# A change to a kernel

A Trainium2 kernel in raw Bass. Each change is traced through the code before it is run; then its result is given, and at the end why.

## The inputs

From the reference program:

~~~python
kernel_name = 'mk_recurrent_d2_jaxref_r8_99eb28'
~~~

The reference program's inputs, by name, type and shape:

~~~text
L0_attn_x: float32 [1, 2048, 128]
L0_attn_w_qkv: float32 [128, 384]
L0_attn_w_out: float32 [128, 128]
L0_attn_b_out: float32 [128]
L0_attn_gamma: float32 [128]
L0_attn_beta: float32 [128]
L0_ffn_attention_mask: float32 [4, 1, 512, 512]
L0_ffn_position_ids: int32 [4, 512]
L0_ffn_router_w: float32 [128, 1]
L0_ffn_router_b: float32 [1]
L0_ffn_wq: float32 [128, 128]
L0_ffn_wk: float32 [128, 128]
L0_ffn_wv: float32 [128, 128]
L0_ffn_wo: float32 [128, 128]
L0_ffn_w1: float32 [128, 512]
L0_ffn_w2: float32 [512, 128]
L0_ffn_ln1: float32 [128]
L0_ffn_ln2: float32 [128]
L1_attn_W_Q: float32 [16, 128, 64]
L1_attn_W_K: float32 [16, 128, 64]
L1_attn_W_V: float32 [16, 128, 64]
L1_attn_W_O: float32 [16, 64, 128]
L1_attn_b_Q: float32 [16, 64]
L1_attn_b_K: float32 [16, 64]
L1_attn_b_V: float32 [16, 64]
L1_attn_b_O: float32 [128]
L1_ffn_w_gate: int32 [384, 128]
L1_ffn_w_up: int32 [384, 128]
L1_ffn_w_down: int32 [128, 384]
~~~

## The kernel

This version passes the check below. Parts that the changes do not touch are left out, as marked.

~~~python
from contextlib import ExitStack
import math
import numpy as np
import concourse.bass as bass
from concourse import mybir
F32 = mybir.dt.float32
F32R = mybir.dt.float32r
BF16 = mybir.dt.bfloat16
I32 = mybir.dt.int32
ALU = mybir.AluOpType
ACT = mybir.ActivationFunctionType
AX_X = mybir.AxisListType.X
P = 128
S = 2048
D = 128
T = S // P
C = 512
NC = S // C
TC = C // P
H = 16
# ... lines 21 to 30 left out
SEL = S // 8 - 1
SLOTS = SEL + 1
NS = SLOTS // P
SELS = [P, SEL - P]
# ... lines 35 to 42 left out
NEG = -1e30
EXP_MAX = 80.0
class Chain:
    def __init__(self, engine, semaphore):
        self.engine, self.semaphore, self.steps = engine, semaphore, 0
    def __call__(self, instruction):
        instruction.then_inc(self.semaphore, 1)
        self.steps += 1
        self.engine.wait_ge(self.semaphore, self.steps)
def rsqrt_refine(link, nc, out, root, square, work):
    link(nc.vector.reciprocal(out, root))
    link(nc.vector.tensor_tensor(work, out, out, ALU.mult))
    link(nc.vector.tensor_tensor(work, work, square, ALU.mult))
    link(nc.vector.tensor_scalar(work, work, -0.5, 1.5, ALU.mult, ALU.add))
    link(nc.vector.tensor_tensor(out, out, work, ALU.mult))
class Shared:
    pass
def prepare(nc, a, sh):
    with ExitStack() as ctx:
        def sb(name, shape, dt=F32):
            return ctx.enter_context(nc.sbuf_tensor(name, shape, dt))
        def sem(name):
            return ctx.enter_context(nc.semaphore(name))
        wqkv = sb("wqkv", [P, 3 * D])
        w_parts = sb("w_parts", [P, 3, D])
        stats = sb("stats", [P, T, 6])
        moments = sb("moments", [P, T, 2])
        var_eps = sb("var_eps", [P, T])
        root = sb("root", [P, T])
# ... lines 72 to 83 stand in the diff
        ident_zero = sem("ident_zero")
        ident_done = sem("ident_done")
        var_done = sem("var_done")
        root_done = sem("root_done")
        norm_step = sem("norm_step")
        normed = sem("normed")
        turned = sem("turned")
        turned_out = sem("turned_out")
        projected = sem("projected")
        high_done = sem("high_done")
        low_done = sem("low_done")
        v_projected = sem("v_projected")
# ... lines 96 to 106 stand in the diff
            for c in range(NC):
# ... lines 108 to 115 stand in the diff
            sp.dma_start(pos_last[:, :], pos_dram[MP - 1:MP].partition_broadcast(P)).then_inc(router_loaded, 16)
            for m in range(2):
                for n in range(PARTS):
                    sp.wait_ge([high_done, low_done][n], NC * (m + 1))
                    to = sh.q_dram[:, n, :] if m == 0 else sh.k_dram[:, n, :, :]
                    sp.dma_start(to, parts[:, m, n, :].bitcast(F32)).then_inc(parts_stored, 16)
            sp.wait_ge(parts_stored, 16 * 2 * PARTS)
        @block.gpsimd
        def _(pool):
            nc.gpsimd.memset(sh.ident[:, :], 0.0).then_inc(ident_zero, 1)
            nc.gpsimd.memset(sh.ones[:, :], 1.0).then_inc(cs_done, 1)
            pool.wait_ge(ident_zero, 1)
            nc.gpsimd.affine_select(out=sh.ident[:, :], in_=sh.ident[:, :], compare_op=ALU.not_equal, fill=1.0,
                                    base=0, pattern=[[-1, P]], channel_multiplier=1).then_inc(ident_done, 1)
            pool.wait_ge(w_loaded, 16)
            for m in range(3):
# ... lines 132 to 137 stand in the diff
            for t in range(T):
                if t % TC == 0:
                    dve.wait_ge(x_loaded[t // TC], 16)
                stat = nc.vector.bn_stats(stats[:, t, :], sh.x[:, t, :])
# ... lines 142 to 145 left out
            nc.vector.tensor_scalar(var_eps[:, :], moments[:, :, 1], LN_EPS, None, ALU.add).then_inc(var_done, 1)
            dve.wait_ge(root_done, 1)
            rsqrt_refine(link, nc, rstd[:, :], root[:, :], var_eps[:, :], newton[:, :])
            for t in range(T):
                nc.vector.tensor_scalar(sh.xa[:, t, 0:D], sh.x[:, t, :], moments[:, t, 0:1], rstd[:, t:t + 1],
                                        ALU.subtract, ALU.mult).then_inc(normed, 1)
            dve.wait_ge(router_loaded, 64)
# ... lines 153 to 174 stand in the diff
            nc.scalar.activation(root[:, :], var_eps[:, :], ACT.Sqrt).then_inc(root_done, 1)
# ... lines 176 to 186 stand in the diff
            for t in range(T):
                pe.wait_ge(normed, t + 1)
                last = nc.tensor.transpose(bank[t // TC][:, (t % TC) * P:(t % TC + 1) * P], sh.xa[:, t, 0:D],
                                           sh.ident[:, :])
                if t % TC == TC - 1:
                    last.then_inc(turned, 1)
            pe.wait_ge(w_parted, 3)
# ... lines 194 to 211 stand in the diff
        q_parts = sh.q_dram[head].rearrange("j n s -> (j n) s")
        queue.dma_start(q_rows[h * ROWS0:(h + 1) * ROWS0, :].bitcast(F32),
                        q_parts.unsqueeze(0).to_broadcast([PARTS, PARTS * HD0, S])).then_inc(loaded, 16)
    k_parts = sh.k_dram[group * GH:(group + 1) * GH].rearrange("h n j s -> (h n j) s")
    queue.dma_start(k_rows[:, :].bitcast(F32),
                    k_parts.unsqueeze(1).to_broadcast([GH * PARTS * HD0, PARTS, S])).then_inc(loaded, 16)
def join_moments(nc, sh, src, t0, tiles):
    for t in range(t0, t0 + tiles):
        last = nc.vector.bn_stats(sh.stats[:, t, :], src[:, t, 0:D])
    return last
def join_variance(nc, link, sh, n, at, var_done):
    for t in range(at.start, at.stop):
        last = nc.vector.bn_aggr(sh.moments[:, n, t, :], sh.stats[:, t, :])
    link(last)
    nc.vector.tensor_scalar(sh.var_eps[:, n, at], sh.moments[:, n, at, 1], LN_EPS, None, ALU.add).then_inc(var_done, 1)
def join_refine(nc, link, sh, n, at, scaled):
    rsqrt_refine(link, nc, sh.rstd[:, n, at], sh.root[:, n, at], sh.var_eps[:, n, at], sh.newton[:, at])
    return nc.vector.scalar_tensor_tensor(out=sh.shift[:, n, at], in0=sh.moments[:, n, at, 0], scalar=-1.0,
                                          in1=sh.rstd[:, n, at], op0=ALU.mult, op1=ALU.mult).then_inc(scaled, 1)
def join_result(nc, link, sh, c, x_done):
    at = slice(c * TC, (c + 1) * TC)
    for t in range(c * TC, (c + 1) * TC):
        last = nc.gpsimd.tensor_scalar(sh.xa[:, t, 0:D], sh.xa[:, t, 0:D], sh.rstd[:, 0, t:t + 1],
                                       sh.shift[:, 0, t:t + 1], ALU.mult, ALU.add)
    link(last)
    link(nc.gpsimd.tensor_tensor(sh.xa[:, at, 0:D], sh.xa[:, at, 0:D], sh.g[:, at, :], ALU.mult))
    nc.gpsimd.tensor_tensor(sh.x[:, at, :], sh.x[:, at, :], sh.xa[:, at, 0:D], ALU.add).then_inc(x_done, 1)
def join_normal(nc, sh, c, normed):
    for t in range(c * TC, (c + 1) * TC):
        last = nc.gpsimd.tensor_scalar(sh.xa[:, t, 0:D], sh.x[:, t, :], sh.rstd[:, 1, t:t + 1],
                                       sh.shift[:, 1, t:t + 1], ALU.mult, ALU.add)
    last.then_inc(normed, 1)
def join_sum(nc, sh, c, mixed):
    at = slice(c * TC, (c + 1) * TC)
    return nc.vector.tensor_tensor(sh.xa[:, at, 0:D], mixed.rearrange("p (t d) -> p t d", d=D), sh.xa[:, at, 0:D], ALU.add)
def divide_turn(nc, dve, sh, turn, out_bank, den_step, steps, out_done):
# ... lines 248 to 250 left out
    nc.vector.tensor_scalar(sh.den[:, :, :], view[:, :, :, HD0], KERN_EPS * math.sqrt(HD0), None, ALU.add)\
# ... lines 252 to 255 left out
    nc.vector.tensor_tensor(heads.rearrange("p t (h j) -> p t h j", j=HD0), view[:, :, :, 0:HD0],
                            sh.den[:, :, :].unsqueeze(3).to_broadcast([P, TC, GH, HD0]), ALU.mult).then_inc(out_done, 1)
def attention0(nc, a, sh):
    with ExitStack() as ctx:
        def sb(name, shape, dt=F32):
            return ctx.enter_context(nc.sbuf_tensor(name, shape, dt))
        def sem(name):
            return ctx.enter_context(nc.semaphore(name))
# ... lines 264 to 296 left out
        normed = sem("o0_normed")
        bank = sh.bank
# ... lines 299 to 307 left out
        SPARE = [s for s in range(STEPS)
                 if s % T == DIVIDE and s >= T or s in AFTER and AFTER[s][1] in DVE_FULL or s < G * T and s % T == 12]
        ON_ACT = [2 * s + 1 for s in SPARE]
# ... lines 311 to 316 left out
        def _(sp):
            load_rows(sp, sh, 2, q_rows[2], k_rows[2], rows_loaded[2])
            load_rows(sp, sh, 3, q_rows[3], k_rows[3], rows_loaded[3])
            sp.dma_start(sh.w_out[:, :], a["L0_attn_w_out"]).then_inc(sh.join_loaded, 16)
            for n, name in enumerate(("b_out", "gamma", "beta")):
                sp.dma_start(sh.rows[:, n, :], a["L0_attn_" + name].partition_broadcast(P)).then_inc(sh.join_loaded, 16)
# ... lines 323 to 325 left out
            sp.dma_start(sh.w_int[:, 2, :], a["L1_ffn_w_down"]).then_inc(sh.join_loaded, 16)
# ... lines 327 to 416 left out
        def _(act):
            def copy_out(turn):
# ... lines 419 to 421 left out
                nc.scalar.copy(sh.o_sb[:, :], out_bank[turn % 2]).then_inc(out_copied, 1)
            def copy_rows(c):
# ... lines 424 to 426 left out
                nc.scalar.copy(oT[:, :], out_bank[1]).then_inc(oT_done, 1)
# ... lines 428 to 450 left out
        def _(dve):
            link = Chain(dve, join_step)
            def join(c, after):
# ... lines 454 to 457 left out
                elif after in STATS:
                    part = STATS.index(after)
                    dve.wait_ge(summed, c + 1)
                    join_moments(nc, sh, sh.xa, c * TC + 2 * part, 2).then_inc(stats_done, 1)
# ... lines 462 to 477 left out
            for s in range(STEPS):
# ... lines 479 to 481 left out
                for m in range(2):
                    n = 2 * s + m
                    if n not in ON_ACT:
# ... lines 485 to 494 left out
def routed0(nc, a, sh):
    with ExitStack() as ctx:
        def sb(name, shape, dt=F32):
            return ctx.enter_context(nc.sbuf_tensor(name, shape, dt))
        def sem(name):
            return ctx.enter_context(nc.semaphore(name))
# ... lines 501 to 503 left out
        INV_FREQ = [float(f) for f in np.float32(1.0) / np.float32(10000.0) ** (
            np.arange(0, HD0, 2, dtype=np.float32) / np.float32(HD0))]
        mask = sb("mask", [P, MT, MP])
        w_att = sh.w_heads[:, 1, 0:H // 2, :].rearrange("p h d -> p (h d)").rearrange("p (m d) -> p m d", d=D)
# ... lines 508 to 520 stand in the diff
        onehot = sb("onehot", [P, T, SLOTS])
        onehotT = sb("onehotT", [P, NS, S])
        row_last = sb("row_last", [P, SLOTS])
        mask_cols = sh.w_heads[:, 2, :, :].rearrange("p h d -> p (h d)").rearrange("p (c s) -> p c s", s=SLOTS)
        mask_sel = sb("mask_sel", [P, NS, SLOTS])
# ... lines 526 to 532 left out
        newton = sb("newton_sel", [P, 2, NS])
        hn = sb("hn", [P, NS, D])
        hnT = sb("hnT", [P, SLOTS])
        rope = sb("rope", [P, 2, 2 * H, HALF])
        qk = sb("qk", [P, NS, 2 * H, 2, HALF])
# ... lines 538 to 548 stand in the diff
            .rearrange("p (n k q) -> p n k q", k=NS, q=SLOTS)
        RING = T * P // (NS * SLOTS)
        top = sb("top", [P, H, NS])
        total = sb("total", [P, NS, H])
        o = sb("o_sel", [P, NS, D])
        oT = sb("oT", [P, SLOTS])
        x1 = sb("x1_sel", [P, NS, D])
        gate = mask_cols[:, 0:FT, :].rearrange("p c s -> p (c s)")
        proc = sb("proc", [P, NS, D])
        mask_loaded = sem("mask_loaded")
        att_loaded = sem("att_loaded")
# ... lines 560 to 569 stand in the diff
        gathered = sem("gathered")
        tail_summed = sem("tail_summed")
        tails_added = sem("tails_added")
        clamped = sem("clamped")
        placed = sem("placed")
# ... lines 575 to 606 left out
        bank = sh.bank
        weight = sh.xa[:, :, D]
        mask_dram = a["L0_ffn_attention_mask"][0, 0]
        block = ctx.enter_context(nc.Block())
        @block.sync
        def _(sp):
            sp.dma_start(mask[:, :, :], mask_dram.rearrange("(t p) c -> p t c", p=P)).then_inc(mask_loaded, 16)
            for n, name in enumerate(("wq", "wk", "wv", "wo")):
                sp.dma_start(w_att[:, n, :], a["L0_ffn_" + name]).then_inc(att_loaded, 16)
            sp.dma_start(ln_b[:, 0, :], a["L0_ffn_ln1"].partition_broadcast(P)).then_inc(att_loaded, 16)
            sp.dma_start(ln_b[:, 1, :], a["L0_ffn_ln2"].partition_broadcast(P)).then_inc(att_loaded, 16)
            load_rows(sp, sh, 0, sh.q_rows[0], sh.k_rows[0], sh.rows_loaded[0])
            sp.dma_start(w1, a["L0_ffn_w1"]).then_inc(mlp_loaded, 16)
            sp.dma_start(w2, a["L0_ffn_w2"].rearrange("(t p) d -> p t d", p=P)).then_inc(mlp_loaded, 16)
            load_rows(sp, sh, 1, sh.q_rows[1], sh.k_rows[1], sh.rows_loaded[1])
# ... lines 622 to 637 stand in the diff
            nc.gpsimd.affine_select(out=head_rows[:, :], in_=head_rows[:, :], compare_op=ALU.is_ge, fill=0.0,
                                    base=HD0 - 1, pattern=[[HD0, H]], channel_multiplier=-1)\
                .then_inc(consts_set, 1)
            nc.gpsimd.memset(sh.v_cols[:, :, :, HD0 + 1:VW], 0.0)
            nc.gpsimd.memset(sh.v_cols[:, :, :, HD0:HD0 + 1], 1.0)
# ... lines 643 to 649 stand in the diff
            nc.gpsimd.tensor_tensor(tails[:, 0, :], tails[:, 0, :], tails[:, 2, :], ALU.add).then_inc(tails_added, 1)
# ... lines 651 to 676 stand in the diff
            nc.vector.scalar_tensor_tensor(out=keep[:, :], in0=rank[:, :], scalar=float(SEL), in1=weight,
                                           op0=ALU.is_equal, op1=ALU.mult, accum_out=thr_part[:, :])\
                .then_inc(thr_ready, 1)
            dve.wait_ge(gathered, 1)
            link(nc.vector.tensor_copy(xs[:, :, :], sh.psum[:, 4:4 + NS, 0:D + 2]))
            def rms_squares(n, src):
                for s in range(NS):
                    last = nc.vector.tensor_tensor_reduce(out=hn[:, s, :], in0=src[:, s, 0:D], in1=src[:, s, 0:D],
                                                          scale=1.0, scalar=0.0, op0=ALU.mult, op1=ALU.add,
                                                          accum_out=square[:, n, s:s + 1])
                link(last)
                nc.vector.tensor_scalar(square[:, n, :], square[:, n, :], 1.0 / D, RMS_EPS, ALU.mult, ALU.add)\
                    .then_inc(square_ready, 1)
            def rms_scale(n, src):
                dve.wait_ge(root_done, n + 1)
                rsqrt_refine(link, nc, rms[:, n, :], root[:, n, :], square[:, n, :], newton[:, n, :])
                for s in range(NS):
                    nc.vector.scalar_tensor_tensor(out=hn[:, s, :], in0=src[:, s, 0:D], scalar=rms[:, n, s:s + 1],
                                                   in1=ln_b[:, n, :], op0=ALU.mult, op1=ALU.mult)\
                        .then_inc(hn_done, 1)
            def take_turned(n, turn_bank):
                dve.wait_ge(hn_turned, n + 1)
                nc.vector.tensor_copy(hnT[:, :], turn_bank[:, 0:SLOTS]).then_inc(hnT_done, 1)
            rms_squares(0, xs)
            for s in range(NS):
                last = nc.vector.tensor_scalar(angle[:, s, :], freq[:, :], xs[:, s, D + 1:D + 2], None, ALU.mult)
            link(last)
            dve.wait_ge(att_loaded, 96)
            rms_scale(0, xs)
            dve.wait_ge(tail_summed, 1)
            dve.wait_ge(thr_spread, 1)
            link(nc.vector.tensor_scalar(keep[:, :], weight, bank[7][:, 0:1], None, ALU.is_le))
            nc.vector.scalar_tensor_tensor(out=row_last[:, :], in0=bank[7][:, SLOTS:2 * SLOTS],
                                           scalar=sh.ident[:, P - 1:P], in1=onehot[:, MT - 1, :],
                                           op0=ALU.mult, op1=ALU.add).then_inc(clamped, 1)
            take_turned(0, bank[6])
            link(nc.vector.tensor_scalar(turns[:, :, :], angle[:, :, :], 1.0 / (2.0 * math.pi), ROUND,
                                         ALU.mult, ALU.add))
            link(nc.vector.tensor_scalar(turns[:, :, :], turns[:, :, :], ROUND, None, ALU.subtract))
            for part in TWO_PI:
                link(nc.vector.scalar_tensor_tensor(out=angle[:, :, :], in0=turns[:, :, :], scalar=-part,
                                                    in1=angle[:, :, :], op0=ALU.mult, op1=ALU.add))
            link(nc.vector.tensor_scalar(trig[:, :, 0, :], angle[:, :, :], math.pi / 2, None, ALU.add))
            link(nc.vector.tensor_scalar(turns[:, :, :], trig[:, :, 0, :], 3.1415925, None, ALU.is_gt))
            link(nc.vector.scalar_tensor_tensor(out=trig[:, :, 1, :], in0=turns[:, :, :], scalar=-2.0 * math.pi,
                                                in1=trig[:, :, 0, :], op0=ALU.mult, op1=ALU.add))
# ... lines 723 to 726 left out
            for s in range(NS):
                dve.wait_ge(qkv_done, s + 1)
                both = bank[4 + s][:, 0:2 * D].rearrange("p (h two j) -> p h two j", two=2, j=HALF)
                sine = trig[:, s, 0:1, :].to_broadcast([P, 2 * H, HALF])
                cosine = trig[:, s, 1:2, :].to_broadcast([P, 2 * H, HALF])
                for half, op in ((0, ALU.subtract), (1, ALU.add)):
                    nc.vector.tensor_tensor(rope[:, 0, :, :], both[:, :, half, :], cosine, ALU.mult)
# ... lines 734 to 739 stand in the diff
                if h == T - MT:
                    dve.wait_ge(mask_taken, 1)
                    link(nc.vector.tensor_copy(mask_sel[:, :, :], bank[7].rearrange("p (s k) -> p s k", s=NS)))
                nc.vector.tensor_scalar(qT[:, (h + MT) % T, :], bank[6][:, 0:SLOTS], head_rows[:, h:h + 1], None,
                                        ALU.mult).then_inc(qkT_done, 1)
            def mask_scores(h):
                dve.wait_ge(scored, h + 1)
                for s in range(NS):
                    last = nc.vector.tensor_tensor_reduce(
                        out=prob[:, h, s, :], in0=bank[h % 2][:, s * SLOTS:s * SLOTS + SEL],
                        in1=mask_sel[:, s, 0:SEL], scale=1.0, scalar=-3.0e38, op0=ALU.add, op1=ALU.max,
                        accum_out=top[:, h, s:s + 1])
                link(last)
                nc.vector.tensor_scalar(top[:, h, :], top[:, h, :], -1.0, None, ALU.mult).then_inc(masked, 1)
# ... lines 754 to 759 left out
            for h in range(H + 2):
                if h < H:
# ... lines 762 to 765 left out
            dve.wait_ge(weighted, H)
            nc.vector.tensor_tensor(o[:, :, :].rearrange("p s (h j) -> p s h j", j=HD0),
                                    bank[4][:, 0:NS * D].rearrange("p (s h j) -> p s h j", s=NS, j=HD0),
                                    total[:, :, :].unsqueeze(3).to_broadcast([P, NS, H, HD0]), ALU.mult)\
                .then_inc(o_done, 1)
            dve.wait_ge(o_turned, 1)
            nc.vector.tensor_copy(oT[:, :], bank[5][:, 0:SLOTS]).then_inc(oT_done, 1)
            dve.wait_ge(mixed, 1)
            link(nc.vector.tensor_tensor(x1[:, :, :], bank[6][:, 0:NS * D].rearrange("p (s d) -> p s d", s=NS),
                                         xs[:, :, 0:D], ALU.add))
# ... lines 776 to 784 left out
            for c in range(NC):
                dve.wait_ge(scattered, c + 1)
                for j in range(TC):
                    t = c * TC + j
                    last = nc.vector.scalar_tensor_tensor(out=sh.g[:, t, :], in0=sh.xa[:, t, 0:D],
                                                          scalar=keep[:, t:t + 1], in1=bank[c][:, j * P:(j + 1) * P],
                                                          op0=ALU.mult, op1=ALU.add)
                last.then_inc(combined, 1)
        @block.scalar
        def _(act):
            def take_placed(s, chunks):
                for c in chunks:
                    act.wait_ge(placed, s * NC + c + 1)
                    nc.scalar.copy(onehotT[:, s, c * C:(c + 1) * C], bank[c]).then_inc(placed_out, 1)
            act.wait_ge(square_ready, 1)
            nc.scalar.activation(root[:, 0, :], square[:, 0, :], ACT.Sqrt).then_inc(root_done, 1)
            take_placed(0, range(NC))
            nc.scalar.activation(idle[:, :], sh.ones[:, 0:1], ACT.Sin)
# ... lines 803 to 805 left out
            take_placed(1, range(2, NC))
            for n in range(2):
                act.wait_ge(cols_taken, n + 1)
                nc.scalar.copy(mask_cols[:, 2 * n:2 * n + 2, :], bank[n].rearrange("p (c s) -> p c s", c=2))\
                    .then_inc(cols_out, 1)
            for h in range(H):
                act.wait_ge(masked, h + 1)
                for s in range(NS):
                    last = nc.scalar.activation(prob[:, h, s, :], prob[:, h, s, :], ACT.Exp, bias=top[:, h, s:s + 1],
                                                accum_out=total[:, s, h:h + 1])
# ... lines 816 to 819 left out
            nc.scalar.activation(gate[:, :], sh.psum[:, 0:2, :].rearrange("p b c -> p (b c)"), ACT.Gelu_apprx_tanh)\
                .then_inc(gated, 1)
            for c in range(NC):
                act.wait_ge(combined, c + 1)
# ... lines 824 to 842 stand in the diff
                    last = nc.tensor.matmul(bank[4 + s][:, 0:D + 2], onehot[:, t, s * P:(s + 1) * P], sh.xa[:, t, :],
                                            start=(t == 0), stop=(t == T - 1))
            last.then_inc(gathered, 1)
            pe.wait_ge(tails_added, 1)
            nc.tensor.matmul(bank[7][:, SLOTS:2 * SLOTS], sh.ones[:, :], tails[:, 0, :], start=True, stop=True)\
                .then_inc(tail_summed, 1)
            pe.wait_ge(thr_ready, 1)
            nc.tensor.matmul(bank[7][:, 0:1], sh.ones[:, :], thr_part[:, :], start=True, stop=True)\
                .then_inc(thr_spread, 1)
            def place(s, chunks):
                for c in chunks:
                    if s:
                        pe.wait_ge(placed_out, (s - 1) * NC + c + 1)
                    for j in range(TC):
                        t = c * TC + j
                        last = nc.tensor.transpose(bank[c][:, j * P:(j + 1) * P], onehot[:, t, s * P:(s + 1) * P],
                                                   sh.ident[:, :])
                    last.then_inc(placed, 1)
            def turn_hn(n, turn_bank):
                for s in range(NS):
                    pe.wait_ge(hn_done, n * NS + s + 1)
                    last = nc.tensor.transpose(turn_bank[:, s * P:(s + 1) * P], hn[:, s, :], sh.ident[:, :])
                last.then_inc(hn_turned, 1)
                pe.wait_ge(hnT_done, n + 1)
            place(0, range(NC))
# ... lines 868 to 872 left out
            place(1, range(2, NC))
            pe.wait_ge(mask_loaded, 16)
            pe.wait_ge(clamped, 1)
            pe.wait_ge(placed_out, NC + 2)
            def rows(r):
                return row_last[:, :] if r == MT - 1 else onehot[:, r, :]
            def mask_columns(c):
                for r in range(MT):
                    last = nc.tensor.matmul(bank[c // 2][:, (c % 2) * SLOTS:(c % 2 + 1) * SLOTS],
# ... lines 882 to 965 left out
def between(nc, a, sh):
    with ExitStack() as ctx:
        def sb(name, shape, dt=F32):
            return ctx.enter_context(nc.sbuf_tensor(name, shape, dt))
        def sem(name):
            return ctx.enter_context(nc.semaphore(name))
# ... lines 972 to 993 left out
        pool_step = sem("pool_step_j")
        x_done = sem("x_done")
        normed = sem("normed_j")
# ... lines 997 to 1006 left out
        bank = sh.bank
# ... lines 1008 to 1011 left out
        def _(pe):
            def turn_xn(c):
                if c == LAST:
                    pe.wait_ge(normed, 1)
# ... lines 1016 to 1082 left out
        def _(act):
# ... lines 1084 to 1087 left out
            def take_xn(c):
                act.wait_ge(xn_turned, c + 1)
                nc.scalar.copy(sh.x_high[:, c * C:(c + 1) * C], bank[c]).then_inc(x_high_done, 1)
                nc.scalar.copy(sh.xnT[:, c * C:(c + 1) * C], bank[c]).then_inc(xnT_done, 1)
# ... lines 1092 to 1104 left out
            nc.scalar.copy(sh.o_sb[:, :], last_bank).then_inc(out_copied, 1)
            take_xn(0)
            for n in range(3):
                act.wait_ge(w_turned, n + 1)
                nc.scalar.copy(wT_int[:, n, :] if n < 2 else wT[:, :], bank[4 + n][:, 0:F1]).then_inc(wT_done, 1)
            act.wait_ge(o_turned, 1)
            nc.scalar.copy(oT[:, :], bank[LAST]).then_inc(oT_done, 1)
# ... lines 1112 to 1125 left out
            nc.scalar.copy(sh.w_high[:, :, :, :], sh.w_heads[:, 0:2, :, :]).then_inc(w_high_done, 1)
# ... lines 1127 to 1190 left out
def second_constants(nc, link, sh, scratch):
    HALF = [slice(0, HD1), slice(HD1, 2 * HD1)]
    for m in range(2):
        masks = scratch[:, m * C:(m + 1) * C].rearrange("p (k h c) -> p k h c", k=2, h=2)
        link(nc.gpsimd.memset(masks, 0.0))
        link(nc.gpsimd.affine_select(out=masks[:, 0, :, :], in_=masks[:, 0, :, :], compare_op=ALU.is_ge,
                                     fill=NEG, base=-m * HD1, pattern=[[HD1, 2], [-1, P]], channel_multiplier=1))
        link(nc.gpsimd.affine_select(out=masks[:, 1, :, :], in_=masks[:, 1, :, :],
                                     compare_op=ALU.not_equal, fill=1.0, base=-m * HD1,
                                     pattern=[[HD1, 2], [-1, P]], channel_multiplier=1))
# ... lines 1201 to 1204 left out
    for m in range(2):
        link(nc.gpsimd.affine_select(out=sh.own_tile[:, :, :], in_=sh.own_tile[:, :, :], compare_op=ALU.not_equal,
                                     fill=1.0, base=-m * HD1, pattern=[[-1, TC], [0, P]], channel_multiplier=1))
def load_heads_start(sp, a, sh):
# ... lines 1209 to 1214 left out
    sp.dma_start(sh.row_o[:, :], a["L1_attn_b_O"].partition_broadcast(P)).then_inc(sh.row_loaded, 16)
    sp.dma_start(sh.wo[:, :, :], a["L1_attn_W_O"].rearrange("(n two) d m -> (two d) n m", two=2))\
        .then_inc(sh.wo_loaded, 16)
def attention1(nc, a, sh, out):
    with ExitStack() as ctx:
        def sb(name, shape, dt=F32):
            return ctx.enter_context(nc.sbuf_tensor(name, shape, dt))
        def sem(name):
            return ctx.enter_context(nc.semaphore(name))
        W = HD1
        HALF = [slice(0, W), slice(W, 2 * W)]
        NP = H // 2
        PR = 6
# ... lines 1228 to 1278 left out
        bias = sb("bias", [P, 3, NP])
# ... lines 1280 to 1285 left out
        prob = sb("prob1", [P, PR, 2, C])
# ... lines 1287 to 1293 left out
        consts_set = sem("consts1_set")
# ... lines 1295 to 1313 left out
        bank = sh.bank
# ... lines 1315 to 1334 left out
        def _(sp):
            for c in range(NC):
                sp.wait_ge(result_done, c + 1)
                sp.dma_start(out[0].rearrange("(t p) d -> p t d", p=P)[:, c * TC:(c + 1) * TC, :],
                             attn[:, c * TC:(c + 1) * TC, :]).then_inc(stored, 16)
            sp.wait_ge(stored, 16 * NC)
        @block.gpsimd
        def _(pool):
            nc.gpsimd.memset(neg_max[:, :, :, :], 0.0).then_inc(consts_set, 1)
            def hide_later(s):
# ... lines 1345 to 1348 left out
                nc.gpsimd.affine_select(out=block, in_=block, compare_op=ALU.is_ge, fill=0.0, base=0,
                                        pattern=[[0, 2], [1, P]], channel_multiplier=-1).then_inc(hidden_later, 1)
            for s, (hp, qc, kt) in enumerate(STEP):
# ... lines 1352 to 1367 left out
                if kt == 0:
                    nc.gpsimd.tensor_copy(sums, prob[:, s % PR, :, :]).then_inc(summed, 1)
# ... lines 1370 to 1372 left out
                else:
                    pool.wait_ge(summed, s)
                    nc.gpsimd.tensor_tensor(sums, sums, prob[:, s % PR, :, q0:C], ALU.add).then_inc(summed, 1)
        @block.tensor
        def _(pe):
# ... lines 1378 to 1466 left out
            def fill(unit):
# ... lines 1468 to 1507 left out
        def _(act):
# ... lines 1509 to 1539 left out
            def copy_out(g):
                act.wait_ge(weighted, CHUNK_LAST[g] + 1)
                if g >= 2:
                    act.wait_ge(unit_filled, AT["mix", (g - 2) // NC, (g - 2) % NC] + 1)
                nc.scalar.copy(z[:, g % 2, :], out_bank).then_inc(z_copied, 1)
# ... lines 1545 to 1563 left out
        def _(dve):
# ... lines 1565 to 1595 left out
            def spread_maxima(hp, c):
# ... lines 1597 to 1599 left out
                nc.vector.tensor_tensor(max_rows[:, at].rearrange("r (j c) -> r j c", j=TC),
                                        unit_both[n % RING][:, 0, 0:P].unsqueeze(1).to_broadcast([P, TC, P]),
                                        own_tile[:, :, :], ALU.mult).then_inc(unit_freed[n % RING], 1)
            def scale(g):
# ... lines 1604 to 1607 left out
                nc.vector.tensor_tensor(z[:, g % 2, :], z[:, g % 2, :], inv[:, :], ALU.mult).then_inc(scaled, 1)
            def add_mixed(hp, qc):
# ... lines 1610 to 1612 left out
                nc.vector.tensor_tensor(attn[:, tiles, :], unit_both[n % RING][:, 0, :].rearrange("p (t d) -> p t d", d=D),
                                        attn[:, tiles, :], ALU.add).then_inc(unit_freed[n % RING], 1)
# ... lines 1615 to 1628 left out
            dve.wait_ge(consts_set, 1)
# ... lines 1630 to 1634 left out
            nc.vector.tensor_copy(attn[:, :, :], row_o[:, :].unsqueeze(1).to_broadcast([P, T, D])).then_inc(bias_spread, 1)
# ... lines 1636 to 1646 left out
INPUTS = [
    "L0_attn_x", "L0_attn_w_qkv", "L0_attn_w_out", "L0_attn_b_out", "L0_attn_gamma", "L0_attn_beta",
    "L0_ffn_attention_mask", "L0_ffn_position_ids", "L0_ffn_router_w", "L0_ffn_router_b", "L0_ffn_wq", "L0_ffn_wk",
# ... lines 1650 to 1653 left out
def build(nc, a, out):
    with ExitStack() as ctx:
        sh = Shared()
        def sb(name, shape, dt=F32):
            return ctx.enter_context(nc.sbuf_tensor(name, shape, dt))
        sh.x = sb("x", [P, T, D])
        sh.xa = sb("xa", [P, T, D + 2])
        sh.xnT = sb("xnT", [P, S])
        sh.g = sb("g", [P, T, D])
        sh.w_heads = sb("w_heads", [P, 3, H, HD1])
        sh.w_high, sh.w_low = (sb(name, [P, 2, H, HD1], F32R) for name in ("w_high", "w_low"))
        sh.x_high, sh.x_low = (sb(name, [P, S], F32R) for name in ("x_high", "x_low"))
        sh.wo = sb("wo", [P, H // 2, D])
        sh.row_o = sb("row_o", [P, D])
        sh.causal, sh.ident_b = (sb(name, [P, 2, P], BF16) for name in ("causal", "ident_b"))
        sh.ones_r = sb("ones_r", [P, P], F32R)
        sh.own_tile = sb("own_tile", [P, TC, P])
        sh.bias_rows = sb("bias_rows", [H // 2, 3 * P])
        sh.bias_loaded, sh.heads_loaded, sh.row_loaded, sh.wo_loaded = (
            ctx.enter_context(nc.semaphore(name))
            for name in ("bias_loaded", "heads_loaded", "row_loaded", "wo_loaded"))
        sh.ident = sb("ident", [P, P])
        sh.ones = sb("ones", [P, P])
        sh.psum = ctx.enter_context(nc.psum_tensor("psum", [P, 8, C], F32))
        sh.bank = [sh.psum[:, b, :] for b in range(8)]
        sh.q_dram = nc.dram_tensor("q_dram", [D, PARTS, S], F32, kind="Internal").ap()
        sh.k_dram = nc.dram_tensor("k_dram", [H, PARTS, HD0, S], F32, kind="Internal").ap()
        with ExitStack() as layer0:
            def sb0(name, shape, dt=F32):
                return layer0.enter_context(nc.sbuf_tensor(name, shape, dt))
            sh.v0 = sb0("v0", [P, T, D])
            sh.v_cols = sb0("v_cols0", [P, T, GH, VW])
# ... lines 1686 to 1693 stand in the diff
            sh.w_out = sb0("w_out", [P, D])
            sh.rows = sb0("rows", [P, 3, D])
            sh.w_int = sb0("w_int", [P, 3, F1], I32)
            sh.stats = sb0("stats_j", [P, T, 6])
# ... lines 1698 to 1701 left out
            sh.join_loaded = layer0.enter_context(nc.semaphore("join_loaded"))
# ... lines 1703 to 1705 left out
def kernel(**inputs):
# ... lines 1707 to 1710 left out
    for name in INPUTS:
        array = np.ascontiguousarray(inputs[name])
        arrays["in_" + name] = array
        a[name] = nc.dram_tensor("in_" + name, array.shape, mybir.dt.from_np(array.dtype), kind="ExternalInput").ap()
    out = nc.dram_tensor("out", (1, S, D), F32, kind="ExternalOutput").ap()
# ... lines 1716 to 1718 left out
~~~

## The check

Each version is built for the chip and then run in the instruction-level simulator with its race detector on. The run must end, and the outputs must be finite and agree with the reference within bounds. A version can fail by a data race, a semaphore race, a deadlock, NaN or inf, wrong values, a read of memory that it has not written, or a refusal by the build. The simulator fills memory that was never written with NaN and refuses most reads of bytes that still belong to an earlier tile.

## Change 1, to the kernel above

~~~diff
--- before.py
+++ after.py
@@ -72,12 +72,13 @@
         rstd = sb("rstd", [P, T])
         newton = sb("newton", [P, T])
         parts = sb("parts", [P, 2, PARTS, S], F32R)
-        router_b = sb("router_b", [P, D])
+        router = sb("router", [P, 1])
+        router_b = sb("router_b", [P, P])
         bias_b = sb("bias_b", [P, 1])
         pos_own = sb("pos_own", [P, MT], I32)
         pos_last = sb("pos_last", [P, 1], I32)
-        product = sb("product", [P, T, D])
-        logit = sb("logit", [P, T])
+        counted = sb("counted", [P, 2, S], BF16)
+        w_row = sh.g[:, :, :].rearrange("p t d -> p (t d)")
         x_loaded = [sem(f"x_loaded{c}") for c in range(NC)]
         w_loaded = sem("w_loaded")
         w_parted = sem("w_parted")
@@ -96,11 +97,22 @@
         v_out = sem("v_out")
         parts_stored = sem("parts_stored")
         router_loaded = sem("router_loaded")
-        logit_done = sem("logit_done")
+        router_spread = sem("router_spread")
+        row_made = sem("row_made")
+        row_out = sem("row_out")
+        column_made = sem("column_made")
+        column_out = sem("column_out")
+        compared = sem("compared")
+        rows_counted = sem("rows_counted")
+        equal_found = sem("equal_found")
+        columns_counted = sem("columns_counted")
+        pool_step = sem("prepare_pool_step")
         cs_done = sem("cs_done")
         pos_dram = a["L0_ffn_position_ids"][0]
         x_view = a["L0_attn_x"][0].rearrange("(t p) d -> p t d", p=P)
         bank = sh.bank
+        ON_ACT = 9
+        V_BANK = [1, 2, 3, 1]
         block = ctx.enter_context(nc.Block())
         @block.sync
         def _(sp):
@@ -108,8 +120,7 @@
                 sp.dma_start(sh.x[:, c * TC:(c + 1) * TC, :], x_view[:, c * TC:(c + 1) * TC, :])\
                     .then_inc(x_loaded[c], 16)
             sp.dma_start(wqkv[:, :], a["L0_attn_w_qkv"]).then_inc(w_loaded, 16)
-            sp.dma_start(router_b[:, :], a["L0_ffn_router_w"].rearrange("d o -> (o d)").partition_broadcast(P))\
-                .then_inc(router_loaded, 16)
+            sp.dma_start(router[:, :], a["L0_ffn_router_w"]).then_inc(router_loaded, 16)
             sp.dma_start(bias_b[:, :], a["L0_ffn_router_b"].partition_broadcast(P)).then_inc(router_loaded, 16)
             sp.dma_start(pos_own[:, :], pos_dram.rearrange("(t p) -> p t", p=P),
                          allow_slow_non_contiguous=True).then_inc(router_loaded, 16)
@@ -132,6 +143,23 @@
                 nc.gpsimd.tensor_copy(w_parts[:, m, :].rearrange("d (h j) -> d h j", j=HD0),
                                       wqkv[:, :].rearrange("d (h c j) -> d c h j", c=3, j=HD0)[:, m])\
                     .then_inc(w_parted, 1)
+            pool.wait_ge(router_loaded, 64)
+            nc.gpsimd.tensor_copy(router_b[:, :], router[:, 0:1].to_broadcast([P, P])).then_inc(router_spread, 1)
+            link = Chain(pool, pool_step)
+            nc.gpsimd.iota(sh.iota[:, :], pattern=[[1, SLOTS]], base=0, channel_multiplier=0,
+                           allow_small_or_imprecise_dtypes=True)
+            nc.gpsimd.iota(sh.before[:, :], pattern=[[P, T]], base=0, channel_multiplier=0,
+                           allow_small_or_imprecise_dtypes=True)
+            nc.gpsimd.memset(sh.one_b[:, :], 1.0)
+            nc.gpsimd.memset(sh.minus_b[:, :], -1.0)
+            pool.wait_ge(row_out, NC)
+            pool.wait_ge(column_out, 1)
+            for t in range(T):
+                last = nc.gpsimd.tensor_scalar(sh.equal[:, t, :], w_row[:, t * P:(t + 1) * P], sh.xa[:, t, D:D + 1], None,
+                                               ALU.is_equal)
+            link(last)
+            nc.gpsimd.affine_select(out=sh.equal[:, :, :], in_=sh.equal[:, :, :], compare_op=ALU.is_gt, fill=0.0,
+                                    base=0, pattern=[[0, T], [1, P]], channel_multiplier=-1).then_inc(equal_found, 1)
         @block.vector
         def _(dve):
             link = Chain(dve, norm_step)
@@ -153,22 +181,23 @@
             nc.vector.tensor_copy(sh.xa[:, 0:MT, D + 1], pos_own[:, :])
             nc.vector.tensor_copy(sh.xa[:, MT:T, D + 1], pos_last[:, 0:1].to_broadcast([P, T - MT]))
             for n in range(2 * NC):
-                for t in range(n * T // (2 * NC), (n + 1) * T // (2 * NC)):
-                    dve.wait_ge(normed, t + 1)
-                    nc.vector.tensor_tensor_reduce(out=product[:, t, :], in0=sh.xa[:, t, 0:D], in1=router_b[:, :],
-                                                   scale=1.0, scalar=0.0, op0=ALU.mult, op1=ALU.add,
-                                                   accum_out=logit[:, t:t + 1]).then_inc(logit_done, 1)
                 m, c = n // NC, n % NC
                 at = slice(c * C, (c + 1) * C)
                 dve.wait_ge(high_done, n + 1)
-                nc.vector.tensor_tensor(parts[:, m, 1, at], bank[4 + n % 2], parts[:, m, 0, at].bitcast(F32),
+                nc.vector.tensor_tensor(parts[:, m, 1, at], bank[4 + c], parts[:, m, 0, at].bitcast(F32),
                                         ALU.subtract).then_inc(low_done, 1)
-            dve.wait_ge(logit_done, T)
-            nc.vector.tensor_scalar(sh.xa[:, :, D], logit[:, :], bias_b[:, 0:1], None, ALU.add)
-            for c in range(NC):
-                dve.wait_ge(v_projected, c + 1)
-                nc.vector.tensor_copy(sh.v0[:, c * TC:(c + 1) * TC, :],
-                                      bank[6 + c % 2].rearrange("p (t d) -> p t d", d=D)).then_inc(v_out, 1)
+            dve.wait_ge(column_made, 1)
+            nc.vector.tensor_copy(sh.xa[:, :, D], bank[0][:, 0:T]).then_inc(column_out, 1)
+            dve.wait_ge(column_out, 1)
+            dve.wait_ge(row_out, NC)
+            for t in range(T):
+                at = slice(sh.LARGER[t], sh.LARGER[t + 1])
+                if t < ON_ACT:
+                    nc.vector.tensor_scalar(sh.larger[:, at], w_row[:, t * P:S], sh.xa[:, t, D:D + 1], None, ALU.is_gt)\
+                        .then_inc(compared, 1)
+                else:
+                    nc.vector.tensor_scalar(sh.larger[:, at], w_row[:, t * P:S], sh.xa[:, t, D:D + 1], None, ALU.is_gt,
+                                            ALU.add, accum_out=sh.counts[:, t:t + 1]).then_inc(compared, 1)
         @block.scalar
         def _(act):
             act.wait_ge(var_done, 1)
@@ -176,11 +205,25 @@
             for c in range(NC):
                 act.wait_ge(turned, c + 1)
                 nc.scalar.copy(sh.xnT[:, c * C:(c + 1) * C], bank[c]).then_inc(turned_out, 1)
+            act.wait_ge(router_loaded, 64)
             for n in range(2 * NC):
                 m, c = n // NC, n % NC
                 at = slice(c * C, (c + 1) * C)
                 act.wait_ge(projected, n + 1)
-                nc.scalar.copy(parts[:, m, 0, at], bank[4 + n % 2]).then_inc(high_done, 1)
+                nc.scalar.copy(parts[:, m, 0, at], bank[4 + c]).then_inc(high_done, 1)
+                if m == 0:
+                    act.wait_ge(row_made, c + 1)
+                    nc.scalar.activation(w_row[:, at], bank[c], ACT.Identity, bias=bias_b[:, 0:1]).then_inc(row_out, 1)
+            for c in range(NC):
+                act.wait_ge(v_projected, c + 1)
+                nc.scalar.copy(sh.v0[:, c * TC:(c + 1) * TC, :],
+                               bank[V_BANK[c]].rearrange("p (t d) -> p t d", d=D)).then_inc(v_out, 1)
+            for t in range(ON_ACT):
+                act.wait_ge(compared, t + 1)
+                if t >= 2:
+                    act.wait_ge(rows_counted, t - 1)
+                nc.scalar.activation(counted[:, t % 2, 0:S - t * P], sh.larger[:, sh.LARGER[t]:sh.LARGER[t + 1]], ACT.Identity,
+                                     accum_out=sh.counts[:, t:t + 1]).then_inc(rows_counted, 1)
         @block.tensor
         def _(pe):
             pe.wait_ge(ident_done, 1)
@@ -194,18 +237,38 @@
             for n in range(2 * NC):
                 m, c = n // NC, n % NC
                 pe.wait_ge(turned_out, c + 1)
-                if n >= 2:
-                    pe.wait_ge(low_done, n - 1)
-                nc.tensor.matmul(bank[4 + n % 2], w_parts[:, m, :], sh.xnT[:, c * C:(c + 1) * C],
+                if m:
+                    pe.wait_ge(low_done, c + 1)
+                nc.tensor.matmul(bank[4 + c], w_parts[:, m, :], sh.xnT[:, c * C:(c + 1) * C],
                                  start=True, stop=True).then_inc(projected, 1)
+                if m == 0:
+                    pe.wait_ge(router_spread, 1)
+                    nc.tensor.matmul(bank[c], router_b[:, :], sh.xnT[:, c * C:(c + 1) * C], start=True, stop=True)\
+                        .then_inc(row_made, 1)
+            pe.wait_ge(row_out, NC)
+            for t in range(T):
+                last = nc.tensor.matmul(bank[0][:, t:t + 1], w_row[0:1, t * P:(t + 1) * P], sh.ones[0:1, 0:1],
+                                        start=True, stop=True)
+            last.then_inc(column_made, 1)
             for c in range(NC):
-                if c >= 2:
-                    pe.wait_ge(v_out, c - 1)
+                if c == NC - 1:
+                    pe.wait_ge(v_out, 1)
                 for j in range(TC):
                     t = c * TC + j
-                    last = nc.tensor.matmul(bank[6 + c % 2][:, j * P:(j + 1) * P], sh.xnT[:, t * P:(t + 1) * P],
+                    last = nc.tensor.matmul(bank[V_BANK[c]][:, j * P:(j + 1) * P], sh.xnT[:, t * P:(t + 1) * P],
                                             w_parts[:, 2, :], start=True, stop=True)
                 last.then_inc(v_projected, 1)
+            pe.wait_ge(low_done, NC + 1)
+            pe.wait_ge(equal_found, 1)
+            for later in range(T):
+                pe.wait_ge(compared, max(later, 1))
+                for t in range(later):
+                    at = sh.LARGER[t] + (later - t) * P
+                    nc.tensor.matmul(bank[4][:, later:later + 1], sh.larger[:, at:at + P], sh.one_b[:, :],
+                                     start=(t == 0), stop=False)
+                last = nc.tensor.matmul(bank[4][:, later:later + 1], sh.equal[:, later, :], sh.minus_b[:, :],
+                                        start=(later == 0), stop=True)
+            last.then_inc(columns_counted, 1)
 def load_rows(queue, sh, group, q_rows, k_rows, loaded):
     for h in range(GH):
         head = slice((group * GH + h) * HD0, (group * GH + h + 1) * HD0)
@@ -508,13 +571,11 @@
         w1 = sh.w_heads[:, 0, 0:H // 2, :].rearrange("p h d -> p (h d)")
         w2 = sh.w_heads[:, 0, H // 2:H, :].rearrange("p h d -> p (h d)").rearrange("p (f d) -> p f d", d=D)
         ln_b = sb("ln_b", [P, 2, D])
-        iota = sb("iota", [P, SLOTS])
-        lower = sb("lower", [P, P])
+        iota = sh.iota
         head_rows = sb("head_rows", [P, H])
         freq = sb("freq", [P, HALF])
         diag = sb("diag", [P, T, P])
-        counts = sb("counts", [P, 2, T])
-        before = sb("before", [P, T])
+        counts, before = sh.counts, sh.before
         rank = sb("rank", [P, T])
         thr_part = sb("thr_part", [P, 1])
         keep = sb("keep", [P, T])
@@ -538,11 +599,8 @@
         vs = sb("vs", [P, NS, D])
         kT = sb("kT", [P, SLOTS])
         qT = onehot
-        LARGER = [t * S - P * (t * (t - 1) // 2) for t in range(T + 1)]
-        prob_room = sb("prob", [P, max(H * NS * SEL, LARGER[T] // 2)])
+        prob_room = sh.prob_room
         prob = prob_room[:, 0:H * NS * SEL].rearrange("p (h s k) -> p h s k", h=H, s=NS)
-        larger = prob_room[:, 0:LARGER[T] // 2].bitcast(BF16)
-        one_b = sb("one_b", [P, 1], BF16)
         idle = sb("idle", [P, 1])
         tails = prob_room[:, 0:(T - MT) // 2 * SLOTS].rearrange("p (t s) -> p t s", s=SLOTS)
         probT = diag[:, :, :].rearrange("p t c -> p (t c)")\
@@ -560,10 +618,6 @@
         mlp_loaded = sem("mlp_loaded")
         pool_step = sem("pool_step")
         consts_set = sem("consts_set")
-        diag_done = sem("diag_done")
-        spread = sem("spread")
-        compared = sem("compared")
-        column_summed = sem("column_summed")
         ranked = sem("ranked")
         thr_ready = sem("thr_ready")
         thr_spread = sem("thr_spread")
@@ -622,16 +676,8 @@
         @block.gpsimd
         def _(pool):
             link = Chain(pool, pool_step)
-            nc.gpsimd.iota(iota[:, :], pattern=[[1, SLOTS]], base=0, channel_multiplier=0,
-                           allow_small_or_imprecise_dtypes=True)
-            nc.gpsimd.iota(before[:, :], pattern=[[P, T]], base=0, channel_multiplier=0,
-                           allow_small_or_imprecise_dtypes=True)
-            nc.gpsimd.memset(one_b[:, :], 1.0)
             for n in range(HALF):
                 nc.gpsimd.memset(freq[:, n:n + 1], INV_FREQ[n])
-            link(nc.gpsimd.memset(lower[:, :], 1.0))
-            link(nc.gpsimd.affine_select(out=lower[:, :], in_=lower[:, :], compare_op=ALU.is_gt, fill=0.0,
-                                         base=0, pattern=[[-1, P]], channel_multiplier=1))
             link(nc.gpsimd.memset(head_rows[:, :], 1.0 / math.sqrt(HD0)))
             link(nc.gpsimd.affine_select(out=head_rows[:, :], in_=head_rows[:, :], compare_op=ALU.is_ge, fill=0.0,
                                          base=0, pattern=[[-HD0, H]], channel_multiplier=1))
@@ -643,7 +689,6 @@
             nc.gpsimd.tensor_copy(sh.v_cols[:, :, :, 0:HD0],
                                   sh.v0[:, :, 0:GH * HD0].rearrange("p t (h j) -> p t h j", j=HD0))
             pool.wait_ge(ranked, T)
-            pool.wait_ge(column_summed, 1)
             link(nc.gpsimd.tensor_tensor(tails[:, :, :], onehot[:, MT:MT + 6, :], onehot[:, MT + 6:T, :], ALU.add))
             link(nc.gpsimd.tensor_tensor(tails[:, 0:3, :], tails[:, 0:3, :], tails[:, 3:6, :], ALU.add))
             link(nc.gpsimd.tensor_tensor(tails[:, 0, :], tails[:, 0, :], tails[:, 1, :], ALU.add))
@@ -651,26 +696,8 @@
         @block.vector
         def _(dve):
             link = Chain(dve, step)
-            for t in range(T):
-                nc.vector.tensor_scalar(diag[:, t, :], sh.ident[:, :], sh.xa[:, t, D:D + 1], None, ALU.mult)\
-                    .then_inc(diag_done, 1)
-            dve.wait_ge(spread, 1)
-            dve.wait_ge(consts_set, 1)
-            every = sh.psum[:, 0:NC, :].rearrange("p b c -> p (b c)")
-            for t in range(T):
-                own = sh.xa[:, t, D:D + 1]
-                nc.vector.tensor_scalar(larger[:, LARGER[t]:LARGER[t + 1]], every[:, t * P:S], own, None, ALU.is_gt,
-                                        ALU.add, accum_out=counts[:, 0, t:t + 1]).then_inc(compared, 1)
-            for t in range(T):
-                last = nc.vector.scalar_tensor_tensor(out=diag[:, t, :], in0=every[:, t * P:(t + 1) * P],
-                                                      scalar=sh.xa[:, t, D:D + 1], in1=lower[:, :],
-                                                      op0=ALU.is_equal, op1=ALU.mult,
-                                                      accum_out=counts[:, 1, t:t + 1])
-            link(last)
-            link(nc.vector.tensor_tensor(rank[:, :], counts[:, 0, :], counts[:, 1, :], ALU.add))
-            link(nc.vector.tensor_tensor(rank[:, :], rank[:, :], before[:, :], ALU.add))
-            dve.wait_ge(column_summed, 1)
-            link(nc.vector.tensor_tensor(rank[:, 1:T], rank[:, 1:T], bank[4][:, 1:T], ALU.subtract))
+            link(nc.vector.tensor_tensor(rank[:, :], counts[:, :], before[:, :], ALU.add))
+            link(nc.vector.tensor_tensor(rank[:, :], rank[:, :], bank[4][:, 0:T], ALU.subtract))
             for t in range(T):
                 nc.vector.tensor_scalar(onehot[:, t, :], iota[:, :], rank[:, t:t + 1], None, ALU.is_equal)\
                     .then_inc(ranked, 1)
@@ -734,6 +761,7 @@
                     link(nc.vector.tensor_tensor(rope[:, 1, :, :], both[:, :, 1 - half, :], sine, ALU.mult))
                     link(nc.vector.tensor_tensor(qk[:, s, :, half, :], rope[:, 0, :, :], rope[:, 1, :, :], op))
                 nc.vector.tensor_copy(vs[:, s, :], bank[4 + s][:, 2 * D:3 * D]).then_inc(roped, 1)
+            dve.wait_ge(consts_set, 1)
             dve.wait_ge(qk_turned, 1)
             nc.vector.tensor_copy(kT[:, :], bank[6][:, SLOTS:2 * SLOTS])
             for h in range(H):
@@ -824,19 +852,6 @@
                 nc.scalar.activation(sh.g[:, c * TC:(c + 1) * TC, :], sh.g[:, c * TC:(c + 1) * TC, :], ACT.Silu)
         @block.tensor
         def _(pe):
-            for t in range(T):
-                pe.wait_ge(diag_done, t + 1)
-                last = nc.tensor.matmul(bank[t // TC][:, (t % TC) * P:(t % TC + 1) * P], sh.ones[:, :], diag[:, t, :],
-                                        start=True, stop=True)
-            last.then_inc(spread, 1)
-            pe.wait_ge(consts_set, 1)
-            for later in range(1, T):
-                pe.wait_ge(compared, later)
-                for t in range(later):
-                    at = LARGER[t] + (later - t) * P
-                    last = nc.tensor.matmul(bank[4][:, later:later + 1], larger[:, at:at + P], one_b[:, :],
-                                            start=(t == 0), stop=(t == later - 1))
-            last.then_inc(column_summed, 1)
             pe.wait_ge(ranked, T)
             for s in range(NS):
                 for t in range(T):
@@ -1686,8 +1701,18 @@
             sh.q_rows = [sh.x_high, sb0("q_rows1", [P, S], F32R)]
             sh.k_rows = [sh.x_low, sb0("k_rows1", [P, S], F32R)]
             sh.rows_loaded = [layer0.enter_context(nc.semaphore(f"rows_loaded{n}")) for n in range(2)]
-            prepare(nc, a, sh)
-            routed0(nc, a, sh)
+            with ExitStack() as routing:
+                def sbr(name, shape, dt=F32):
+                    return routing.enter_context(nc.sbuf_tensor(name, shape, dt))
+                sh.LARGER = [t * S - P * (t * (t - 1) // 2) for t in range(T + 1)]
+                sh.prob_room = sbr("prob", [P, max(H * NS * SEL, sh.LARGER[T] // 2)])
+                sh.larger = sh.prob_room[:, 0:sh.LARGER[T] // 2].bitcast(BF16)
+                sh.equal = sbr("equal", [P, T, P], BF16)
+                sh.counts, sh.before = (sbr(name, [P, T]) for name in ("counts", "before"))
+                sh.iota = sbr("iota", [P, SLOTS])
+                sh.one_b, sh.minus_b = (sbr(name, [P, 1], BF16) for name in ("one_b", "minus_b"))
+                prepare(nc, a, sh)
+                routed0(nc, a, sh)
             sh.o0 = sb0("o0", [P, 2, TC, G * GH * HD0])
             sh.o_sb = sb0("o_sb", [P, C])
             sh.den = sb0("den", [P, TC, GH])
~~~

### Trace

1. The diff, hunk by hunk.
- `prepare` buffers: `router` [P,1], `counted` bf16 [P,2,S] and `w_row` (a view of `sh.g`) come in; `router_b` is now [P,P]; `product` and `logit` go.
- `prepare` names: semaphores `router_spread`, `row_made`, `row_out`, `column_made`, `column_out`, `compared`, `rows_counted`, `equal_found`, `columns_counted`, `prepare_pool_step`; `ON_ACT = 9`, `V_BANK = [1, 2, 3, 1]`.
- Sync: `router` is loaded as a column.
- Pool: broadcast to `router_b`, iotas, `one_b`, `minus_b`, `sh.equal`.
- DVE: banks become `4 + c`; the column goes to `xa[:, :, D]`; the compares write `sh.larger`.
- ACT: `w_row`, `v0` and the sums of `counted`.
- PE: row matmuls in banks 0-3, columns in bank 0, v in banks 1-3, rank columns in bank 4.
- `routed0` buffers: `iota`, `counts`, `before` and `prob_room` are taken from `sh`; `lower`, `one_b` and four semaphores go.
- `routed0` pool: iotas, `one_b`, `lower` and the `column_summed` wait go.
- `routed0` DVE: the diag and compare phase goes; the `consts_set` wait moves below the rope loop.
- `routed0` PE: the spread and column loops go with their waits.
- `build`: a `routing` stack around `prepare` and `routed0`.

2. Router load. The loads counted on `router_loaded` are `router`, `bias_b`, `pos_own` and `pos_last`: 4 × 16 = 64, which pool, ACT and DVE each wait for. Every element of `router_b[k, :]` holds weight k, so `matmul(bank[c], router_b, xnT)` gives the same logit row on all partitions.

3. Banks 0-3. Is the transpose still being read when the row matmul writes bank c? `pe.wait_ge(turned_out, c + 1)` precedes it. The column matmuls into bank 0 come after `pe.wait_ge(row_out, NC)`, so ACT has left banks 0-3. V takes banks 1, 2, 3; the fourth returns to bank 1 behind `pe.wait_ge(v_out, 1)`. DVE reads bank 0 after `column_made`, and nothing in this block writes bank 0 again.

4. Banks 4-7. For n=0..3 PE writes banks 4..7; at n=4 it waits `low_done` 1, at n=7 `low_done` 4. Each DVE subtraction waited for `high_done`, so ACT's copy is finished too. Rank columns in bank 4 wait `low_done` NC+1 = 5, the subtraction of n=4, which is the last reader of bank 4.

5. Can these waits form a cycle? ACT at n=0 needs `row_made` 1, which needs `router_spread`; pool gives that after the loads and `w_parted`, before its own wait on `row_out`. PE's m=1 trips need only DVE subtractions. DVE's `column_made` wait follows all eight subtractions. ACT's `compared` waits come after its v copies. Every chain runs forward.

6. `sh.ones[0:1, 0:1]` in the column matmul: its memset on pool stands before the instructions raising `ident_done` and `router_spread`, both awaited by PE. The Trainium skill's GPSIMD page gives each Q7 core its own share of each instruction, taken in turn, so completion of the later one on all eight cores covers the memset's share on each.

7. Compare loop. `LARGER[1]` = 2048, `LARGER[2]` = 3968, `LARGER[16]` = 17408, so `prob` is 8704 words (H·NS·SEL = 8160 is smaller). DVE waits its own `column_out` and `row_out` 4 first. ACT at t waits `compared` t+1; `counted` slot t % 2 is reused after `rows_counted` t-1, meaning activation t-2 is done. Columns 0-8 of `counts` come from ACT and 9-15 from DVE, all 16 covered. Sums go to fp32.

8. Values. `equal[p,t,q]` is kept for q > p; times -1 and summed over p it gives minus the number of equal earlier tokens in the tile. Subtracting bank 4 therefore adds that count and removes the column sum, as the old `lower` formula did. At later=0 the only matmul has `start` and `stop` true, so column 0 is written. At later=15, `compared` 15 covers t=0..14. The groups are sequential, so clearing the bits of bank 4 at a `start` harms no open group.

9. Space. In `routed0`, `equal` adds 4096 B while `lower` returns 512 B and `counts` 64 B. The base tensors are 88704 B and the printed large `routed0` tensors exceed 100000 B before the change, with `v0`, `v_cols`, `q_rows1` and `k_rows1` another 32768 B if VW is 32. That is about 224.4 KB before and 228.0 KB after, against 229376 B active. Some sizes are in left-out lines, and a reserved 16 KiB would already have refused the passing version, so no refusal follows from printed lines.

10. Removed waits in `routed0`. DVE formerly ran `dve.wait_ge(consts_set, 1)` before the comparisons. It covered everything pool issued ahead of that increment: `iota`, `before`, `one_b`, `freq`, `lower`, `head_rows`. The first three moved into `prepare`; `lower` is gone. `head_rows` is read after the relocated wait. What of `freq`? Pool still writes it in this block: `nc.gpsimd.memset(freq[:, n:n + 1], INV_FREQ[n])` for n = 0..3, with no increment of its own.

11. The reader is `nc.vector.tensor_scalar(angle[:, s, :], freq[:, :], xs[:, s, D + 1:D + 2], None, ALU.mult)`, directly after `rms_squares(0, xs)`. The relocated wait stands after the rope loop, far below. DVE's waits before this read are its own `link` steps and `dve.wait_ge(gathered, 1)`.

12. Could `gathered` carry pool's order? PE now begins with `pe.wait_ge(ranked, T)`, raised by DVE alone, then runs the gather matmuls and raises `gathered`. `pe.wait_ge(tails_added, 1)` comes after it. The old PE `consts_set` wait and its `column_summed` chain are deleted. DVE's `tail_summed`, which does descend from pool, is awaited only after `angle` and `rms_scale`. No semaphore path connects the four memsets to the read.

13. Does the earlier block boundary help? The memsets are issued inside `routed0`'s own block, so a barrier before it orders nothing here. Pool probably finishes four tiny memsets long before DVE gets there, but the Trainium skill's overview page says the engines run in parallel and synchronize only through semaphores. The access pair is unordered on every schedule.

14. Remaining places. `prob_room` is overwritten by `tails` only after `ranked` and in a later block than the `larger` readers. `mask_scores` and the `qT` writes stay below the new wait.

15. Weighing: the arithmetic and the new `prepare` synchronization close. The one fault is the `freq` read, a cross-engine read after write in SBUF with no ordering left; the race detector is expected to report it. Values would probably be right otherwise, and space is the lesser risk.

Verdict before the run: it fails with a data race (chance of passing: 6 in 100).

### Result

The version failed with a data race.

~~~text
RaceCondition: Single-core race (core 0)
READ(freq) without proper synchronization with prior op WRITE(freq) which is Pool instruction #34, but this READ is only synchronized with Pool instructions through #33.
Prior Instruction I-577 :  PL Memset out=[dt.float32@freq_set:[[4, 128], [1, 1]]] mode=Const constant=1065353216 
Current Instruction I-627 : DVE TensorScalarPtr out=[dt.float32@angle_set:[[8, 128], [1, 4]]] in=[dt.float32@freq_set:[[4, 128], [1, 4]], dt.float32@xs_set+129:[[260, 128], [1, 1]]] op0=AluOpType.mult reverse0=False op1=AluOpType.bypass reverse1=False apply_transpose=False is_tensor_scalar_addr=False is_scalar_tensor_tensor=False is_tensor_tensor_scan=False negate_second_output=False 
~~~

## Trying a fix

Steps 10 to 12 found it. The message's I-577, Pool instruction #34, is a `freq` memset; I-627 is the DVE `angle` read, ordered only through #33. The relocated `consts_set` wait stands too low; directly before the `angle` loop it covers both `freq` and `head_rows`.

~~~diff
--- before.py
+++ after.py
@@ -726,4 +726,5 @@
                 nc.vector.tensor_copy(hnT[:, :], turn_bank[:, 0:SLOTS]).then_inc(hnT_done, 1)
             rms_squares(0, xs)
+            dve.wait_ge(consts_set, 1)
             for s in range(NS):
                 last = nc.vector.tensor_scalar(angle[:, s, :], freq[:, :], xs[:, s, D + 1:D + 2], None, ALU.mult)
@@ -762,5 +763,4 @@
                     link(nc.vector.tensor_tensor(qk[:, s, :, half, :], rope[:, 0, :, :], rope[:, 1, :, :], op))
                 nc.vector.tensor_copy(vs[:, s, :], bank[4 + s][:, 2 * D:3 * D]).then_inc(roped, 1)
-            dve.wait_ge(consts_set, 1)
             dve.wait_ge(qk_turned, 1)
             nc.vector.tensor_copy(kT[:, :], bank[6][:, SLOTS:2 * SLOTS])
~~~

Pool raises `consts_set` on the last `head_rows` select, issued after all four `freq` memsets, so the DVE read becomes ordered, as it was in the passing version. Pool reaches that increment before its wait on `ranked`, through its own chain only, so no cycle arises. No space or semaphore is added. The remaining risk is a second race or a wrong value later in the run, which the first fault hid; the traced arithmetic makes that the smaller part. Chance of passing: 88 in 100.

The patched version stopped with an error in the simulator.

~~~text
RuntimeError: Attempt to update semaphore #137 stored but uncleared and last updated by cs_done
~~~

### A second try, on top of the first

The first cause held: the `freq` race is gone, and a fault that it hid shows. The message says that semaphore #137 was updated while still holding a value last written as `cs_done`. `cs_done` belongs to `prepare`; its one printed increment is the memset of `sh.ones`, and no printed line waits for it. It is created last there, so its stack releases it first. Likely its number was handed out again to a later name without being cleared. The change adds ten semaphores to `prepare`, removes `logit_done`, and removes four from `routed0`: five more in all, which likely brings the reuse about. A repair must return those five. `cs_done` and `columns_counted` have no waiter. `router_spread` and `equal_found` can continue pool's `w_parted` at 4 and 5, and `column_made` can continue PE's `row_made` at NC + 1.

~~~diff
--- before.py
+++ after.py
@@ -98,15 +98,10 @@
         parts_stored = sem("parts_stored")
         router_loaded = sem("router_loaded")
-        router_spread = sem("router_spread")
         row_made = sem("row_made")
         row_out = sem("row_out")
-        column_made = sem("column_made")
         column_out = sem("column_out")
         compared = sem("compared")
         rows_counted = sem("rows_counted")
-        equal_found = sem("equal_found")
-        columns_counted = sem("columns_counted")
         pool_step = sem("prepare_pool_step")
-        cs_done = sem("cs_done")
         pos_dram = a["L0_ffn_position_ids"][0]
         x_view = a["L0_attn_x"][0].rearrange("(t p) d -> p t d", p=P)
@@ -135,5 +130,5 @@
         def _(pool):
             nc.gpsimd.memset(sh.ident[:, :], 0.0).then_inc(ident_zero, 1)
-            nc.gpsimd.memset(sh.ones[:, :], 1.0).then_inc(cs_done, 1)
+            nc.gpsimd.memset(sh.ones[:, :], 1.0)
             pool.wait_ge(ident_zero, 1)
             nc.gpsimd.affine_select(out=sh.ident[:, :], in_=sh.ident[:, :], compare_op=ALU.not_equal, fill=1.0,
@@ -145,5 +140,5 @@
                     .then_inc(w_parted, 1)
             pool.wait_ge(router_loaded, 64)
-            nc.gpsimd.tensor_copy(router_b[:, :], router[:, 0:1].to_broadcast([P, P])).then_inc(router_spread, 1)
+            nc.gpsimd.tensor_copy(router_b[:, :], router[:, 0:1].to_broadcast([P, P])).then_inc(w_parted, 1)
             link = Chain(pool, pool_step)
             nc.gpsimd.iota(sh.iota[:, :], pattern=[[1, SLOTS]], base=0, channel_multiplier=0,
@@ -160,5 +155,5 @@
             link(last)
             nc.gpsimd.affine_select(out=sh.equal[:, :, :], in_=sh.equal[:, :, :], compare_op=ALU.is_gt, fill=0.0,
-                                    base=0, pattern=[[0, T], [1, P]], channel_multiplier=-1).then_inc(equal_found, 1)
+                                    base=0, pattern=[[0, T], [1, P]], channel_multiplier=-1).then_inc(w_parted, 1)
         @block.vector
         def _(dve):
@@ -187,5 +182,5 @@
                 nc.vector.tensor_tensor(parts[:, m, 1, at], bank[4 + c], parts[:, m, 0, at].bitcast(F32),
                                         ALU.subtract).then_inc(low_done, 1)
-            dve.wait_ge(column_made, 1)
+            dve.wait_ge(row_made, NC + 1)
             nc.vector.tensor_copy(sh.xa[:, :, D], bank[0][:, 0:T]).then_inc(column_out, 1)
             dve.wait_ge(column_out, 1)
@@ -243,5 +238,5 @@
                                  start=True, stop=True).then_inc(projected, 1)
                 if m == 0:
-                    pe.wait_ge(router_spread, 1)
+                    pe.wait_ge(w_parted, 4)
                     nc.tensor.matmul(bank[c], router_b[:, :], sh.xnT[:, c * C:(c + 1) * C], start=True, stop=True)\
                         .then_inc(row_made, 1)
@@ -250,5 +245,5 @@
                 last = nc.tensor.matmul(bank[0][:, t:t + 1], w_row[0:1, t * P:(t + 1) * P], sh.ones[0:1, 0:1],
                                         start=True, stop=True)
-            last.then_inc(column_made, 1)
+            last.then_inc(row_made, 1)
             for c in range(NC):
                 if c == NC - 1:
@@ -260,5 +255,5 @@
                 last.then_inc(v_projected, 1)
             pe.wait_ge(low_done, NC + 1)
-            pe.wait_ge(equal_found, 1)
+            pe.wait_ge(w_parted, 5)
             for later in range(T):
                 pe.wait_ge(compared, max(later, 1))
@@ -269,5 +264,4 @@
                 last = nc.tensor.matmul(bank[4][:, later:later + 1], sh.equal[:, later, :], sh.minus_b[:, :],
                                         start=(later == 0), stop=True)
-            last.then_inc(columns_counted, 1)
 def load_rows(queue, sh, group, q_rows, k_rows, loaded):
     for h in range(GH):
~~~

Five semaphores leave, so the total returns to that of the passing version, and the named one is gone. `w_parted` is still raised by pool alone and `row_made` by PE alone, each in program order, so the merged counts keep their meaning. `sh.ones` stays ordered by `ident_done`, and the rank columns by the end of the block. The risk is the reading of the message: if reuse does not depend on the total, another number may fail. Chance of passing: 66 in 100.

The patched version passed the check.

The passing run bears out the moved `consts_set` wait, which the second run had already carried past the race, and the five fewer semaphores; no chip ran it. The patch orders the `freq` read and takes away the semaphore that the second message named; the wait in its old place is no longer needed. It gives up separate names: `w_parted` and `row_made` now carry several meanings. That numbers are handed out again uncleared stays a guess at left-out lines. The second try's "A repair must return those five" is not shown: removing `cs_done` alone, or fewer than five, might have sufficed.

## Why change 1 failed

The rule that decides the race is the skill's: engines synchronize only through semaphores, so a wait must stand before the engine's first read of what it covers, unless another path of semaphores orders that read. In the passing kernel the `consts_set` wait ahead of the comparisons protected `freq` as well. A chip has no ordering there either; likely Pool finishes in time, but stale `freq` is possible (not run).

The second fault is one of bookkeeping. A semaphore number that still holds a count must not be updated under another name, because a wait for at least a count would start from the old value. The passing kernel likely used few enough semaphores never to meet such a number. The runs show that removing five, as many as the change added on balance and with the older `cs_done` among them, suffices; they do not show how the numbers are handed out.

The trace in hindsight. The verdict was right, and by the reported cause: steps 10 to 12 named it. Step 15 went too far with "The one fault": once the race was mended, the simulator stopped at a semaphore still holding a count. Step 1 lists the new semaphores and says that four leave `routed0`, but it leaves out that `logit_done` goes, and no step weighs their number as step 9 weighs space.

Recounted and right: 17408 elements, 8704 words, 8160, the 88704 B base, `low_done` 5 and `compared` 15. Step 9's total near 228.0 KB rests on sizes in left-out lines; its doubt is settled, since the version was built and simulated. Step 13's view that an earlier block boundary cannot order writes inside `routed0` agrees with the count in the first message. The patched version keeps the arithmetic of steps 7 and 8 and its outputs agreed with the reference, so that arithmetic holds within the bounds of the check.

To carry over. When a phase is removed or moved, list every write that its waits covered, unsignalled memsets before the increment included, and put the wait before the earliest remaining reader that nothing else orders, not only before the reader that seemed to own it. Count the semaphores that a change adds as well as the bytes; where their number matters, those that nothing awaits are the first to drop.
